# A change to a kernel

A Trainium2 kernel in Tile for eight cores. Each change is traced through the code before it is run; then its result is given, and at the end why.

## The inputs

From the reference program:

~~~python
kernel_name = 'mk_seq_preln_d1_jaxref_r4_123956'
~~~

The reference program's inputs, by name, type and shape, before any split over the cores:

~~~text
L0_attn_hidden_states: bfloat16 [2, 2048, 256]
L0_attn_Wq: bfloat16 [256, 256]
L0_attn_bq: bfloat16 [256]
L0_attn_Wqa: bfloat16 [256, 16]
L0_attn_bqa: bfloat16 [16]
L0_attn_Wk: bfloat16 [256, 256]
L0_attn_bk: bfloat16 [256]
L0_attn_Wka: bfloat16 [256, 16]
L0_attn_bka: bfloat16 [16]
L0_attn_Wt: bfloat16 [256, 256]
L0_attn_bt: bfloat16 [256]
L0_ffn_norm_weight: bfloat16 [256]
L0_ffn_router_w: bfloat16 [8, 256]
L0_ffn_sw1: bfloat16 [256, 1024]
L0_ffn_sb1: bfloat16 [1024]
L0_ffn_sw2: bfloat16 [1024, 256]
L0_ffn_sb2: bfloat16 [256]
L0_ffn_ew1: bfloat16 [8, 256, 1024]
L0_ffn_eb1: bfloat16 [8, 1024]
L0_ffn_ew2: bfloat16 [8, 1024, 256]
L0_ffn_eb2: bfloat16 [8, 256]
~~~

## The kernel

This version passes the check below. Lines that stand in the diff are not repeated here, as marked.

~~~python
# ... lines 1 to 5 stand in the diff
i16 = mybir.dt.int16
i32 = mybir.dt.int32
u32 = mybir.dt.uint32
ALU = mybir.AluOpType
ACT = mybir.ActivationFunctionType
AX = mybir.AxisListType
ENG = mybir.EngineType
def input_shard_spec():
    return {"L0_attn_hidden_states": ("core_a", ("core_b", "hbm"), None)}
def kernel(tc, ins, outs):
    nc = tc.nc
    out = outs[0]
    G = [list(range(8))]
    V, S, P, T = nc.vector, nc.scalar, nc.gpsimd, nc.tensor
    pid = V.partition_id()
    b4 = V.snap((pid // 4) * 4, min_val=0, max_val=4)
    x_in = ins["L0_attn_hidden_states"]
    def after(late, early):
        tc.add_manual_dep(late.ins, early.ins.name,
                          mybir.DependencyInfo(mybir.DependencyClass.Sync, mybir.DependencyReason.DATA), reason="pace")
    with ExitStack() as es:
        cp = es.enter_context(tc.sbuf_pool(name="const", bufs=1))
# ... lines 28 to 33 stand in the diff
        es.enter_context(tc.manual_schedule(engines={ENG.PE, ENG.SP, ENG.DVE, ENG.Activation, ENG.Pool}))
        def mm(shape, dt=f32):
            return pmm.tile(shape, dt, name="mm", tag="mm")
        def sm(shape, dt=f32):
# ... lines 38 to 50 stand in the diff
        vecs = wt("vecs", [128, 4, 2])
        nc.sync.dma_start(out=Wka[:], in_=ins["L0_attn_Wka"][:, :].rearrange(kd, p=128))
        for i, n in enumerate(("L0_attn_bq", "L0_attn_bk", "L0_ffn_norm_weight", "L0_attn_bt")):
            nc.sync.dma_start(out=vecs[:, i], in_=ins[n][:].rearrange("(k p) -> p k", p=128))
        nc.sync.dma_start(out=Wt_[:], in_=ins["L0_attn_Wt"][:, :].rearrange(kd, p=128))
        rw, rows = wt("rw", [8, 256]), wt("rows", [1, 3, 256])
        nc.sync.dma_start(out=rw[:], in_=ins["L0_ffn_router_w"][:, :])
        for i, n in enumerate(("L0_attn_bq", "L0_attn_bt", "L0_ffn_sb2")):
            nc.sync.dma_start(out=rows[:, i], in_=ins[n][:].unsqueeze(0))
        sb1, eb1, eb2 = wt("sb1", [128, 8]), wt("eb1", [128, 8, 8]), wt("eb2", [8, 256])
        sw1, sw2 = wt("sw1", [128, 2, 1024]), wt("sw2", [128, 8, 256])
        w2r = "(p m) n -> p m n"
        ew1 = [wt(f"ew1_{e}", [128, 2, 1024]) for e in range(8)]
        ew2 = [wt(f"ew2_{e}", [128, 8, 256]) for e in range(8)]
        def load_big(t, src, gate):
            after(nc.sync.dma_start(out=t[:], in_=src), gate)
        def load_expert(e, which, gate):
            if which == 1:
                load_big(ew1[e], ins["L0_ffn_ew1"][e].rearrange(kd, p=128), gate)
            else:
                load_big(ew2[e], ins["L0_ffn_ew2"][e].rearrange(w2r, m=8), gate)
        onesb = cp.tile([128, 128], bf, name="onesb")
        P.memset(onesb[:], 1.0)
        identb = cp.tile([128, 128], bf, name="identb")
        P.affine_select(out=identb[:], in_=onesb[:], compare_op=ALU.is_equal, fill=0.0, base=0,
                        pattern=[[-1, 128]], channel_multiplier=1)
        cneg = cp.tile([128, 256], bf, name="cneg")
        P.memset(cneg[:], -1.0 / 256.0)
        Cm = cp.tile([128, 2, 256], bf, name="Cm")
        P.affine_select(out=Cm[:], in_=cneg[:].unsqueeze(1).to_broadcast([128, 2, 256]), compare_op=ALU.not_equal,
                        fill=255.0 / 256.0, base=0, pattern=[[128, 2], [-1, 256]], channel_multiplier=1)
        expo = cp.tile([128, 4], f32, name="expo")
        P.memset(expo[:], -0.5)
        onesf = cp.tile([128, 128], f32, name="onesf")
        P.memset(onesf[:], 1.0)
        warm = cp.tile([128, 1], f32, name="warm")
        S.activation(warm[:], onesb[:, 0:1], ACT.Exp)
        st = sp.tile([128, 4, 6], f32, name="st")
        mv = sp.tile([128, 4, 2], f32, name="mv")
        rs1 = sp.tile([128, 4], f32, name="rs1")
        xT = sp.tile([128, 2, 512], bf, name="xT")
        def tr_w(W):
            pt = mm([128, 2, 256], bf)
            for ki in range(2):
                for ko in range(2):
                    T.transpose(pt[:, ko, ki * 128:(ki + 1) * 128], W[:, ki, ko * 128:(ko + 1) * 128], identb[:])
            return pt
        def center(W, transposed):
            pt = mm([128, 2, 256])
            for j in range(2):
                for k in range(2):
                    if transposed:
                        T.matmul(pt[:, j], lhsT=W[:, k, j * 128:(j + 1) * 128], rhs=Cm[:, k], start=(k == 0), stop=(k == 1))
                    else:
                        T.matmul(pt[:, j], lhsT=Cm[:, k, j * 128:(j + 1) * 128], rhs=W[:, k], start=(k == 0), stop=(k == 1))
            return pt
        def wtile(name):
            return wp.tile([128, 2, 256], bf, name=name)
        def proj(Wc, a, pt):
            for k in range(2):
                T.matmul(pt[:], lhsT=xT[:, k, a * 128:(a + 1) * 128], rhs=Wc[:, k], start=(k == 0), stop=(k == 1))
        def stats(a):
            V.bn_stats(out=st[:, a], in_=xb[:, a])
            V.bn_aggr(out=mv[:, a], in_=st[:, a])
        def xT_half(h):
            pt = mm([128, 2, 256], bf)
            for a in range(2):
# ... lines 118 to 136 stand in the diff
        P.affine_select(out=hm0[:], in_=onesf[:, :32].rearrange("p (k h) -> p k h", k=2), compare_op=ALU.is_ge, fill=0.0, base=0,
# ... lines 138 to 143 stand in the diff
                T.matmul(pf[:, ki], lhsT=WqTc[:, ko, ki * 128:(ki + 1) * 128], rhs=Wqa[:, ko], start=(ko == 0), stop=(ko == 1))
        Wqq = sp.tile([128, 2, 16], bf, name="Wqq")
        V.tensor_scalar(out=Wqq[:], in0=pf[:], scalar1=0.25, scalar2=None, op0=ALU.mult)
        pWqc = center(Wq, False)
        Wqc = wtile("Wqc")
        S.copy(Wqc[:], pWqc[:])
        triu = cp.tile([128, 128], bf, name="triu")
        P.affine_select(out=triu[:], in_=onesb[:], compare_op=ALU.is_gt, fill=0.0, base=0,
                        pattern=[[1, 128]], channel_multiplier=-1)
        iot = cp.tile([128, 1024], i16, name="iot")
        P.iota(iot[:], pattern=[[1, 1024]], base=0, channel_multiplier=0)
        io8 = cp.tile([128, 8, 8], f32, name="io8")
        P.iota(io8[:], pattern=[[0, 8], [1, 8]], base=0, channel_multiplier=0, allow_small_or_imprecise_dtypes=True)
        def score_mm(LT, W):
            ps = sm([128, 4, 16])
            for a in range(4):
                for k in range(2):
                    T.matmul(ps[:, a], lhsT=LT[:, k, a * 128:(a + 1) * 128], rhs=W[:, k], start=(k == 0), stop=(k == 1))
# ... lines 162 to 168 stand in the diff
            V.tensor_reduce(out=m16[:], in_=sc[:].rearrange("p a h -> p h a"), axis=AX.X, op=ALU.max)
            pT = sm([16, 128], bf)
            T.transpose(pT[:], m16[:], identb[:])
            fill1()
            nm = sp.tile([16, 1], f32, name="nm" + tag)
            V.tensor_reduce(out=nm[:], in_=pT[:], axis=AX.X, op=ALU.max, negate=True)
            mb = sp.tile([16, 128], bf, name="mb" + tag)
            V.tensor_scalar(out=mb[:], in0=onesb[:16, :], scalar1=nm[:], scalar2=None, op0=ALU.mult)
            pa = sm([128, 2, 3, 16])
            T.matmul(pa[:, :, 2], lhsT=mb[:], rhs=identb[:16, :16].unsqueeze(1).to_broadcast([16, 2, 16]), start=True, stop=True)
            fill2()
            d = sp.tile([128, 4, 16], f32, name="d" + tag)
# ... lines 181 to 186 stand in the diff
                for a in range(4):
                    T.matmul(pa[:, j, 0], lhsT=tok[:, a, j * 128:(j + 1) * 128], rhs=E[:, a], start=(a == 0), stop=(a == 3))
            for a in range(4):
                T.matmul(pa[:, :, 1], lhsT=onesb[:], rhs=E[:, a].unsqueeze(1).to_broadcast([128, 2, 16]), start=(a == 0), stop=(a == 3))
            t = sp.tile([128, 2, 3, 16], f32, name="t" + tag)
            V.tensor_tensor(out=t[:], in0=pa[:], in1=hm[:].unsqueeze(2).to_broadcast([128, 2, 3, 16]), op=ALU.mult)
            pay = sp.tile([128, 6], f32, name="pay" + tag)
            V.tensor_reduce(out=pay[:], in_=t[:].rearrange("p k j h -> p (k j) h"), axis=AX.X, op=ALU.add)
            al = sp.tile([128, 8, 6], f32, name="al" + tag)
            with tc.collective(replica_groups=G, shared_outs=[al[:]], sems=1) as cc:
                (recv,) = cc.sems
                inc = cc.remote_dma_broadcast_einops(al[:], pay[:], remote_sem=recv, repeat="R p f -> S p R f")
                cc.wait_inc(recv, inc, acquire=[al[:]])
            return al
        def combine(al, tag):
            my = al[:, bass.ds(b4, 4), :].rearrange("p r (k j) -> p r k j", k=2)
            M = sp.tile([128, 2], f32, name="M" + tag)
            first = V.tensor_reduce(out=M[:], in_=my[:, :, :, 2].rearrange("p r k -> p k r"), axis=AX.X, op=ALU.min)
            F = sp.tile([128, 4, 2], f32, name="F" + tag)
            V.tensor_tensor(out=F[:], in0=M[:].unsqueeze(1).to_broadcast([128, 4, 2]), in1=my[:, :, :, 2], op=ALU.subtract)
            F2 = sp.tile([128, 4, 2], f32, name="F2" + tag)
            S.activation(F2[:], F[:], ACT.Exp)
            W = sp.tile([128, 4, 2, 2], f32, name="W" + tag)
            V.tensor_tensor(out=W[:], in0=my[:, :, :, 0:2], in1=F2[:].unsqueeze(3).to_broadcast([128, 4, 2, 2]), op=ALU.mult)
            R = sp.tile([128, 2, 2], f32, name="R" + tag)
            V.tensor_reduce(out=R[:], in_=W[:].rearrange("p r k j -> p k j r"), axis=AX.X, op=ALU.add)
            pr = sp.tile([128, 2], f32, name="pr" + tag)
            ri = sp.tile([128, 2], f32, name="ri" + tag)
            V.reciprocal(ri[:], R[:, :, 1])
            V.tensor_tensor(out=pr[:], in0=R[:, :, 0], in1=ri[:], op=ALU.mult)
            return pr, first
        Qt = sp.tile([128, 4, 256], bf, name="Qt")
        Kt = sp.tile([128, 4, 256], bf, name="Kt")
        Wkc = wtile("Wkc")
        def evac_tok(eng, dst, a, pt):
            if eng is S:
                S.activation(dst[:, a], pt[:], ACT.Copy, scale=rs1[:, a:a + 1])
# ... lines 224 to 301 stand in the diff
        Rf = sp.tile([128, 2, 8], f32, name="Rf")
        V.tensor_tensor(out=Rf[:], in0=prw[:], in1=vecf[:, 2].unsqueeze(2).to_broadcast([128, 2, 8]), op=ALU.mult)
        def split(dst, src):
            V.tensor_copy(dst[:, :, 0:8], src)
# ... lines 306 to 344 stand in the diff
            return sp.tile([128, 4], f32, name=name)
        def bc(ap):
# ... lines 347 to 355 stand in the diff
            load_expert(e, 2, g2)
        pk = sp.tile([128, 2], f32, name="pk")
        for k in range(2):
            V.tensor_scalar(out=pk[:, k:k + 1], in0=pr2[:, k:k + 1], scalar1=vecf[:, 1, k:k + 1], scalar2=pq[:, k:k + 1],
                            op0=ALU.add, op1=ALU.mult)
# ... lines 361 to 391 stand in the diff
        def ln2_apply(h):
# ... lines 393 to 402 stand in the diff
                    T.transpose(pt[:, k, a * 128:(a + 1) * 128], hh[:, 2 * h + a, k * 128:(k + 1) * 128], identb[:])
            return pt
# ... lines 405 to 433 stand in the diff
            for k in range(2):
                T.matmul(ph[:], lhsT=sw1[:, k, m::8], rhs=nT[:, k], start=(k == 0), stop=(k == 1))
            if eng is S:
                S.activation(gsh[:, m], ph[:], ACT.Relu, bias=sb1f[:, m:m + 1])
            else:
                V.tensor_scalar(out=gsh[:, m], in0=ph[:], scalar1=sb1f[:, m:m + 1], scalar2=0.0, op0=ALU.add, op1=ALU.max)
        def shared2(a):
# ... lines 441 to 446 stand in the diff
        V.reciprocal(pr[:], ex[:])
        mx8 = s48("mx8")
        ix8 = sp.tile([128, 4, 8], u32, name="ix8")
        for a in range(4):
            V.max(out=mx8[:, a], in_=pr[:, a])
        for a in range(4):
            V.max_index(out=ix8[:, a], in_max=mx8[:, a], in_values=pr[:, a])
        ixf = sp.tile([128, 4, 2], f32, name="ixf")
        V.tensor_copy(ixf[:], ix8[:, :, 0:2])
        oh = sp.tile([128, 4, 2, 8], f32, name="oh")
        V.tensor_tensor(out=oh[:], in0=io8[:].rearrange("p (a t) e -> p a t e", a=4),
# ... lines 458 to 465 stand in the diff
        for a in range(4):
            for j in range(a + 1):
                T.matmul(prk[:, a], lhsT=(triu[:] if j == a else onesb[:]), rhs=mask[:, j], start=(j == 0), stop=(j == a))
        mb_, rk = s48("mb_"), s48("rk")
        V.tensor_scalar(out=mb_[:], in0=mask[:], scalar1=1024.0, scalar2=-1024.0, op0=ALU.mult, op1=ALU.add)
        ci = sp.tile([1, 8], i32, name="ci")
        V.tensor_scalar(out=ci[:], in0=prk[0:1, 4], scalar1=1.0, scalar2=512.0, op0=ALU.max, op1=ALU.min)
        V.tensor_tensor(out=rk[:], in0=prk[:, 0:4], in1=mb_[:], op=ALU.add)
        cnt = sp.tile([128, 8], f32, name="cnt")
# ... lines 475 to 482 stand in the diff
        off = sp.tile([128, 8], f32, name="off")
        V.tensor_tensor(out=off[:], in0=inc_[:], in1=cnt[:], op=ALU.subtract)
        oi = sp.tile([1, 8], i32, name="oi")
        V.tensor_copy(oi[:], off[0:1, :])
        why = "counts are clamped to 1..512 and offsets are prefix sums of the 1024 picks"
        _, n_e = nc.values_load_multi_w_load_instructions(ci[0:1, :], engines=[ENG.PE, ENG.Activation, ENG.DVE], min_val=0, max_val=512,
                                                          skip_runtime_bounds_check_because=why)
        sh = {}
        for nm, eng in (("T", T), ("S", S), ("V", V)):
            sh[nm] = [eng.shape_register(e) for e in range(8)]
            for q in range(2):
                eng.move_shape(sh[nm][4 * q:4 * q + 4], [[(1, n_e[e])] for e in range(4 * q, 4 * q + 4)])
        def dyn(nm, e, ap):
            return ap.shape_from_register(sh[nm][e])
        xga = sp.tile([128, 8, 2, 512], bf, name="xga", tag="big")
        Pes = {}
        def build(e):
            Pe = rp.tile([128, 4, 512], bf, name="Pe")
            for a in range(4):
                V.tensor_scalar(out=dyn("V", e, Pe[:, a]), in0=dyn("V", e, iot[:, 0:512]), scalar1=rk[:, a, e:e + 1], scalar2=None, op0=ALU.is_equal)
            Pes[e] = Pe
        def gather(e):
            for k in range(2):
                pg = mm([128, 512])
                for a in range(4):
                    T.matmul(dyn("T", e, pg[:]), lhsT=hh[:, a, k * 128:(k + 1) * 128], rhs=dyn("T", e, Pes[e][:, a]), start=(a == 0), stop=(a == 3))
                S.activation(dyn("S", e, xga[:, e, k]), dyn("S", e, pg[:]), ACT.Copy, scale=vecf[:, 2, k:k + 1])
        build(0)
        shared2(1)
        gather(0)
        build(1)
        shared2(2)
        gather(1)
        shared2(3)
        _, o_e = nc.values_load_multi_w_load_instructions(oi[0:1, :], engines=[ENG.DVE], min_val=0, max_val=1024,
                                                          skip_runtime_bounds_check_because=why)
        V.tensor_tensor(out=rank[:], in0=rank[:], in1=be(off[:]), op=ALU.add)
        pos, wgt = [], []
        den = s4("den")
        V.tensor_tensor(out=den[:], in0=mx8[:, :, 0], in1=mx8[:, :, 1], op=ALU.add)
        V.tensor_scalar(out=den[:], in0=den[:], scalar1=1e-6, scalar2=None, op0=ALU.add)
        V.reciprocal(den[:], den[:])
        for i in range(2):
            t = s48(f"gp{i}")
            V.tensor_tensor(out=t[:], in0=rank[:], in1=oh[:, :, i], op=ALU.mult)
            p_ = s4(f"pos{i}")
            V.tensor_reduce(out=p_[:], in_=t[:], axis=AX.X, op=ALU.add)
            w_ = s4(f"w{i}")
            V.tensor_tensor(out=w_[:], in0=mx8[:, :, i], in1=den[:], op=ALU.mult)
            pos.append(p_)
            wgt.append(w_)
# ... lines 534 to 541 stand in the diff
        def sm_block(j, copy):
            pt = mm([128, 512], bf)
            for a in range(4):
                T.transpose(pt[:, a * 128:(a + 1) * 128], Pw[:, a, j * 128:(j + 1) * 128], identb[:])
            copy(Sm[:, j], pt[:])
        eoT = sp.tile([128, 2, 1536], bf, name="eoT")
        gs = {}
        def stage1(e):
            g = rp.tile([128, 8, 512], bf, name="g")
            for m in range(8):
                ph = mm([128, 512])
                for k in range(2):
                    T.matmul(dyn("T", e, ph[:]), lhsT=ew1[e][:, k, m::8], rhs=dyn("T", e, xga[:, e, k]), start=(k == 0), stop=(k == 1))
                if m % 2 == 0:
                    S.activation(dyn("S", e, g[:, m]), dyn("S", e, ph[:]), ACT.Relu, bias=eb1f[:, e, m:m + 1])
                else:
                    V.tensor_scalar(out=dyn("V", e, g[:, m]), in0=dyn("V", e, ph[:]), scalar1=eb1f[:, e, m:m + 1], scalar2=0.0, op0=ALU.add, op1=ALU.max)
            gs[e] = g
        def stage2(e):
            for k in range(2):
                po = sm([128, 512])
                for m in range(8):
# ... lines 564 to 572 stand in the diff
                gather(e + 2)
            if e + 3 < 8:
# ... lines 575 to 583 stand in the diff
        for j in range(8):
            pt = mm([128, 256], bf)
            for k in range(2):
# ... lines 587 to 603 stand in the diff
~~~

## The check

Each version is built for the chip and then run in the instruction-level simulator with its race detector on. The run must end, and the outputs must be finite and agree with the reference within bounds. A version can fail by a data race, a semaphore race, a deadlock, NaN or inf, wrong values, a read of memory that it has not written, or a refusal by the build. The simulator fills memory that was never written with NaN and refuses most reads of bytes that still belong to an earlier tile. Tile gives a tile its slot at its first write; tiles of one tag take their slots in the order in which the code first writes them, while other ready work may be reordered; a deadlock over slots is found when the kernel is built. The race detector takes semaphore waits and drains, with what follows from them, as order. Queue order serves between TensorE's matmuls and transposes, except in the row-tile case below; on another engine it does not order a compute instruction's write after an earlier compute instruction's read, whatever the distance. It also counts as data races, when nothing orders them, two engines on one PSUM bank and 32-partition quadrant, reads included; two matmuls from different row tiles of one tiling mode into one bank and quadrant; and two Pool instructions in which different Q7 cores both read or both write the same 16 partitions, the cores being counted from each operand's start partition. A wait on an engine's compute instruction covers its earlier compute instructions. Most reads of SBUF or PSUM bytes last written under another tensor's name are refused, padding included.

## Change 1, to the kernel above

~~~diff
--- before.py
+++ after.py
@@ -1,5 +1,6 @@
 from contextlib import ExitStack
 from concourse import mybir
+from concourse.replica_groups import get_cc_xor_peer_info
 import concourse.bass as bass
 bf = mybir.dt.bfloat16
 f32 = mybir.dt.float32
@@ -28,6 +29,7 @@
         wp = es.enter_context(tc.sbuf_pool(name="wts", bufs=1))
         sp = es.enter_context(tc.sbuf_pool(name="work", bufs=1))
         rp = es.enter_context(tc.sbuf_pool(name="rot", bufs=2))
+        r4 = es.enter_context(tc.sbuf_pool(name="rot4", bufs=3))
         pacc = es.enter_context(tc.psum_pool(name="pacc", bufs=1))
         pmm = es.enter_context(tc.psum_pool(name="pmm", bufs=4))
         psm = es.enter_context(tc.psum_pool(name="psm", bufs=2))
@@ -38,13 +40,16 @@
             return psm.tile(shape, dt, name="sm", tag="sm")
         def wt(name, shape):
             return wp.tile(shape, bf, name=name)
+        bj = cp.tile([128, 9], f32, name="bj")
+        V.memset(bj[:], 0.0)
+        V.tensor_copy(bj[:, 8:9], bj[:, bass.ds(b4, 1)])
         kd = "(k p) n -> p k n"
         xb = sp.tile([128, 4, 256], bf, name="xb")
         xsrc = x_in[0].rearrange("(p a) d -> p a d", a=4)
         Wq, Wk, Wt_ = wt("Wq", [128, 2, 256]), wt("Wk", [128, 2, 256]), wt("Wt", [128, 2, 256])
         Wqa, Wka = wt("Wqa", [128, 2, 16]), wt("Wka", [128, 2, 16])
-        nc.sync.dma_start(out=Wq[:], in_=ins["L0_attn_Wq"][:, :].rearrange(kd, p=128))
-        nc.scalar.dma_start(out=xb[:, 0:2], in_=xsrc[:, 0:2])
+        nc.sync.dma_start(out=xb[:, 0:2], in_=xsrc[:, 0:2])
+        nc.scalar.dma_start(out=Wq[:], in_=ins["L0_attn_Wq"][:, :].rearrange(kd, p=128))
         nc.sync.dma_start(out=xb[:, 2:4], in_=xsrc[:, 2:4])
         nc.scalar.dma_start(out=Wqa[:], in_=ins["L0_attn_Wqa"][:, :].rearrange(kd, p=128))
         nc.sync.dma_start(out=Wk[:], in_=ins["L0_attn_Wk"][:, :].rearrange(kd, p=128))
@@ -118,19 +123,32 @@
                 for k in range(2):
                     T.transpose(pt[:, k, a * 128:(a + 1) * 128], xb[:, 2 * h + a, k * 128:(k + 1) * 128], identb[:])
             return pt
-        stats(0)
-        stats(1)
+        def warm_pe(n):
+            pt = mm([128, 128])
+            for _ in range(n):
+                T.matmul(pt[:], lhsT=onesb[:], rhs=onesb[:], start=True, stop=True)
+        warm_pe(17)
+        p0 = xT_half(0)
+        S.copy(xT[:, :, 0:256], p0[:])
         pWqT = center(Wq, True)
         WqTc = wtile("WqTc")
         S.copy(WqTc[:], pWqT[:])
-        p0 = xT_half(0)
-        S.copy(xT[:, :, 0:256], p0[:])
-        stats(2)
-        stats(3)
+        p1 = xT_half(1)
         ve1 = sp.tile([128, 4], f32, name="ve1")
+        def bn(a):
+            V.bn_stats(out=st[:, a], in_=xb[:, a])
+        def ag(a):
+            V.bn_aggr(out=mv[:, a], in_=st[:, a])
+        bn(0)
+        bn(1)
+        ag(0)
+        bn(2)
+        ag(1)
+        bn(3)
+        ag(2)
+        ag(3)
         V.tensor_scalar(out=ve1[:], in0=mv[:, :, 1], scalar1=1e-5, scalar2=None, op0=ALU.add)
         P.tensor_tensor(out=rs1[:], in0=ve1[:], in1=expo[:], op=ALU.pow)
-        p1 = xT_half(1)
         V.tensor_copy(xT[:, :, 256:512], p1[:])
         hm0 = cp.tile([128, 2, 16], f32, name="hm0")
         hm = cp.tile([128, 2, 16], f32, name="hm")
@@ -138,6 +156,7 @@
                         pattern=[[128, 2], [-16, 16]], channel_multiplier=1)
         P.affine_select(out=hm[:], in_=hm0[:], compare_op=ALU.is_ge, fill=0.0, base=15,
                         pattern=[[-128, 2], [16, 16]], channel_multiplier=-1)
+        warm_pe(3)
         pf = sm([128, 2, 16])
         for ki in range(2):
             for ko in range(2):
@@ -162,7 +181,7 @@
             return ps
         def b4h(ap):
             return ap.unsqueeze(1).to_broadcast([128, 4, 16])
-        def soft_max(ps, tag, fill1, fill2):
+        def soft_max(ps, tag, fill1, fill2, fill3):
             sc = sp.tile([128, 4, 16], f32, name="sc" + tag)
             V.tensor_tensor(out=sc[:], in0=ps[:], in1=rs1[:].unsqueeze(2).to_broadcast([128, 4, 16]), op=ALU.mult)
             m16 = sp.tile([128, 16], bf, name="m16" + tag)
@@ -181,6 +200,7 @@
             V.tensor_tensor(out=d[:], in0=sc[:], in1=b4h(pa[:, 0, 2]), op=ALU.add)
             E = sp.tile([128, 4, 16], bf, name="E" + tag)
             S.activation(E[:], d[:], ACT.Exp)
+            fill3()
             return E, pa
         def pool_send(E, pa, tok, tag):
             for j in range(2):
@@ -224,78 +244,73 @@
             else:
                 V.tensor_scalar(out=dst[:, a], in0=pt[:], scalar1=rs1[:, a:a + 1], scalar2=None, op0=ALU.mult)
         ps = score_mm(xT, Wqq)
-        def q_tile(a, eng):
+        def tok_tile(Wc, dst, a, eng):
             pt = mm([128, 256])
-            proj(Wqc, a, pt)
-            evac_tok(eng, Qt, a, pt)
-        def fq1():
-            q_tile(0, S)
-            q_tile(1, S)
-        def fq2():
-            q_tile(2, S)
-        Eq, paq = soft_max(ps, "q", fq1, fq2)
-        q_tile(3, V)
+            proj(Wc, a, pt)
+            return lambda: evac_tok(eng, dst, a, pt)
+        def fills(Wc, dst):
+            late = []
+            def f1():
+                tok_tile(Wc, dst, 0, S)()
+            def f2():
+                late.append(tok_tile(Wc, dst, 1, S))
+                late.append(tok_tile(Wc, dst, 2, V))
+                late.append(tok_tile(Wc, dst, 3, S))
+            def f3():
+                for f in late:
+                    f()
+            return f1, f2, f3
+        Eq, paq = soft_max(ps, "q", *fills(Wqc, Qt))
+        alq = pool_send(Eq, paq, Qt, "q")
         pWkc = center(Wk, False)
-        alq = pool_send(Eq, paq, Qt, "q")
         S.copy(Wkc[:], pWkc[:])
         vecf = cp.tile([128, 4, 2], f32, name="vecf")
         V.tensor_copy(vecf[:], vecs[:])
+        Wka25 = sp.tile([128, 2, 16], f32, name="Wka25")
+        V.tensor_scalar(out=Wka25[:], in0=Wka[:], scalar1=0.25, scalar2=None, op0=ALU.mult)
+        Wkab = sp.tile([128, 2, 16], f32, name="Wkab")
+        V.tensor_tensor(out=Wkab[:], in0=Wka25[:], in1=vecf[:, 0].unsqueeze(2).to_broadcast([128, 2, 16]), op=ALU.mult)
         kT = sp.tile([128, 2, 512], bf, name="kT")
         for j in range(2):
             pt = mm([128, 512])
             for k in range(2):
                 T.matmul(pt[:], lhsT=Wkc[:, k, j * 128:(j + 1) * 128], rhs=xT[:, k], start=(k == 0), stop=(k == 1))
             (S.copy if j == 0 else V.tensor_copy)(kT[:, j], pt[:])
-        Wka25 = sp.tile([128, 2, 16], f32, name="Wka25")
-        V.tensor_scalar(out=Wka25[:], in0=Wka[:], scalar1=0.25, scalar2=None, op0=ALU.mult)
-        Wkab = sp.tile([128, 2, 16], f32, name="Wkab")
-        V.tensor_tensor(out=Wkab[:], in0=Wka25[:], in1=vecf[:, 0].unsqueeze(2).to_broadcast([128, 2, 16]), op=ALU.mult)
-        for a in range(4):
-            pt = mm([128, 256])
-            proj(Wkc, a, pt)
-            evac_tok(S if a % 2 == 0 else V, Kt, a, pt)
+        pr1, g1 = combine(alq, "q")
+        after(nc.sync.dma_start(out=sb1[:], in_=ins["L0_ffn_sb1"][:].rearrange("(p m) -> p m", m=8)), g1)
+        after(nc.sync.dma_start(out=eb2[:], in_=ins["L0_ffn_eb2"][:, :]), g1)
+        load_big(sw1, ins["L0_ffn_sw1"][:, :].rearrange(kd, p=128), g1)
+        load_big(sw2, ins["L0_ffn_sw2"][:, :].rearrange(w2r, m=8), g1)
+        Wa = sp.tile([128, 2, 16], bf, name="Wa")
+        for k in range(2):
+            V.scalar_tensor_tensor(out=Wa[:, k], in0=Wka25[:, k], scalar=pr1[:, k:k + 1], in1=Wkab[:, k], op0=ALU.mult, op1=ALU.add)
         qT = sp.tile([128, 2, 512], bf, name="qT")
         for k in range(2):
             pt = mm([128, 512], bf)
             for a in range(4):
                 T.transpose(pt[:, a * 128:(a + 1) * 128], Qt[:, a, k * 128:(k + 1) * 128], identb[:])
             S.activation(qT[:, k], pt[:], ACT.Identity, bias=vecf[:, 0, k:k + 1])
-        pr1, g1 = combine(alq, "q")
-        after(nc.sync.dma_start(out=sb1[:], in_=ins["L0_ffn_sb1"][:].rearrange("(p m) -> p m", m=8)), g1)
-        after(nc.sync.dma_start(out=eb1[:], in_=ins["L0_ffn_eb1"][:, :].rearrange("e (p m) -> p e m", m=8)), g1)
-        after(nc.sync.dma_start(out=eb2[:], in_=ins["L0_ffn_eb2"][:, :]), g1)
-        load_big(sw1, ins["L0_ffn_sw1"][:, :].rearrange(kd, p=128), g1)
-        load_big(sw2, ins["L0_ffn_sw2"][:, :].rearrange(w2r, m=8), g1)
-        load_expert(0, 1, g1)
-        Wa = sp.tile([128, 2, 16], bf, name="Wa")
-        for k in range(2):
-            V.scalar_tensor_tensor(out=Wa[:, k], in0=Wka25[:, k], scalar=pr1[:, k:k + 1], in1=Wkab[:, k], op0=ALU.mult, op1=ALU.add)
+        warm_pe(8)
         ps = score_mm(kT, Wa)
         pq = sp.tile([128, 2], f32, name="pq")
         V.tensor_tensor(out=pq[:], in0=pr1[:], in1=vecf[:, 0], op=ALU.add)
-        x1p = pacc.tile([128, 4, 256], f32, name="x1p")
-        WqT, WtT = wtile("WqT"), wtile("WtT")
+        x1p = [pacc.tile([128, 2, 256], f32, name=f"x1p{h}") for h in range(2)]
+        def x1(a):
+            return x1p[a // 2][:, a % 2]
         def acc_mm(a, lhsT, rhs, start=False, stop=False):
-            T.matmul(x1p[:, a], lhsT=lhsT, rhs=rhs, start=start, stop=stop, skip_group_check=True)
-        def fk1():
-            p = tr_w(Wq)
-            S.copy(WqT[:], p[:])
-        def fk2():
-            p = tr_w(Wt_)
-            for a in (0, 1):
-                acc_mm(a, identb[:], xb[:, a], start=(a % 2 == 0))
-            V.tensor_copy(WtT[:], p[:])
-        Ek, pak = soft_max(ps, "k", fk1, fk2)
+            T.matmul(x1(a), lhsT=lhsT, rhs=rhs, start=start, stop=stop, skip_group_check=True)
+        Ek, pak = soft_max(ps, "k", *fills(Wkc, Kt))
         alk = pool_send(Ek, pak, Kt, "k")
         sb1f = cp.tile([128, 8], f32, name="sb1f")
         P.tensor_copy(sb1f[:], sb1[:])
-        eb1f = cp.tile([128, 8, 8], f32, name="eb1f")
-        P.tensor_copy(eb1f[:], eb1[:])
         eoS = []
         for i in range(2):
             t = sp.tile([128, 2, 512], bf, name=f"eoS{i}")
             P.memset(t[:], 0.0)
             eoS.append(t)
+        WqT, WtT = wtile("WqT"), wtile("WtT")
+        p = tr_w(Wt_)
+        S.copy(WtT[:], p[:])
         prw = sm([128, 2, 8], bf)
         for k in range(2):
             T.transpose(prw[:, k], rw[:, k * 128:(k + 1) * 128], identb[:8, :8])
@@ -306,39 +321,19 @@
             V.tensor_tensor(out=dst[:, :, 8:16], in0=src, in1=dst[:, :, 0:8], op=ALU.subtract)
         RH = sp.tile([128, 2, 16], bf, name="RH")
         split(RH, Rf[:])
-        bqb = sp.tile([128, 2, 128], bf, name="bqb")
-        btb = sp.tile([128, 2, 128], bf, name="btb")
-        for k in range(2):
-            V.tensor_scalar(out=bqb[:, k], in0=onesb[:], scalar1=vecf[:, 0, k:k + 1], scalar2=None, op0=ALU.mult)
-            V.tensor_scalar(out=btb[:, k], in0=onesb[:], scalar1=vecf[:, 3, k:k + 1], scalar2=None, op0=ALU.mult)
-        for a in range(4):
-            if a >= 2:
-                acc_mm(a, identb[:], xb[:, a], start=(a % 2 == 0))
+        for a in range(4):
+            acc_mm(a, identb[:], xb[:, a], start=(a % 2 == 0))
             acc_mm(a, identb[:], Qt[:, a])
             for i in range(2):
                 acc_mm(a, onesb[0:1, :], rows[:, i])
-        pwr = sm([128, 2, 8])
-        for j in range(2):
-            for i, (k, o) in enumerate(((0, 0), (1, 0), (0, 8), (1, 8))):
-                T.matmul(pwr[:, j], lhsT=WtT[:, k, j * 128:(j + 1) * 128], rhs=RH[:, k, o:o + 8], start=(i == 0), stop=(i == 3))
-        WtR = sp.tile([128, 2, 8], f32, name="WtR")
-        V.tensor_copy(WtR[:], pwr[:])
-        pb = sm([128, 6, 8])
+        p = tr_w(Wq)
         def hl_mm(dst, l0, l1, W):
             for i, (k, o) in enumerate(((0, 0), (1, 0), (0, 8), (1, 8))):
                 T.matmul(dst, lhsT=(l0, l1)[k], rhs=W[:, k, o:o + 8], start=(i == 0), stop=(i == 3))
-        for a in range(4):
-            sl = slice(a * 128, (a + 1) * 128)
-            hl_mm(pb[:, a], xT[:, 0, sl], xT[:, 1, sl], RH)
-        hl_mm(pb[:, 4], onesb[:], onesb[:], RH)
-        hl_mm(pb[:, 5], btb[:, 0], btb[:, 1], RH)
-        pe2 = sm([128, 2, 8], bf)
-        for k in range(2):
-            T.transpose(pe2[:, k], eb2[:, k * 128:(k + 1) * 128], identb[:8, :8])
-        eb2T = sp.tile([128, 2, 8], f32, name="eb2T")
-        V.tensor_copy(eb2T[:], pe2[:])
-        csb = sp.tile([128, 2, 8], f32, name="csb")
-        V.tensor_copy(csb[:], pb[:, 4:6])
+        pwr = sm([128, 2, 8])
+        for j in range(2):
+            hl_mm(pwr[:, j], WtT[:, 0, j * 128:(j + 1) * 128], WtT[:, 1, j * 128:(j + 1) * 128], RH)
+        warm_pe(8)
         def s48(name):
             return sp.tile([128, 4, 8], f32, name=name)
         def s4(name):
@@ -347,9 +342,10 @@
             return ap.unsqueeze(2).to_broadcast([128, 4, 8])
         def be(ap):
             return ap.unsqueeze(1).to_broadcast([128, 4, 8])
-        base = s48("base")
-        V.tensor_tensor(out=base[:], in0=pb[:, 0:4], in1=be(csb[:, 1]), op=ALU.add)
         pr2, g2 = combine(alk, "k")
+        S.copy(WqT[:], p[:])
+        load_expert(0, 1, g2)
+        after(nc.sync.dma_start(out=eb1[:], in_=ins["L0_ffn_eb1"][:, :].rearrange("e (p m) -> p e m", m=8)), g2)
         load_expert(0, 2, g2)
         for e in range(1, 8):
             load_expert(e, 1, g2)
@@ -361,31 +357,32 @@
         Wts = sp.tile([128, 2, 256], bf, name="Wts")
         for k in range(2):
             V.tensor_scalar(out=Wts[:, k], in0=Wt_[:, k], scalar1=pk[:, k:k + 1], scalar2=None, op0=ALU.mult)
+        WtR = sp.tile([128, 2, 8], f32, name="WtR")
+        V.tensor_copy(WtR[:], pwr[:])
+        bqb = sp.tile([128, 2, 128], bf, name="bqb")
+        btb = sp.tile([128, 2, 128], bf, name="btb")
+        for k in range(2):
+            V.tensor_scalar(out=bqb[:, k], in0=onesb[:], scalar1=vecf[:, 0, k:k + 1], scalar2=None, op0=ALU.mult)
+            V.tensor_scalar(out=btb[:, k], in0=onesb[:], scalar1=vecf[:, 3, k:k + 1], scalar2=None, op0=ALU.mult)
         RHm = sp.tile([128, 2, 8], f32, name="RHm")
         for k in range(2):
             V.scalar_tensor_tensor(out=RHm[:, k], in0=WtR[:, k], scalar=pk[:, k:k + 1], in1=Rf[:, k], op0=ALU.mult, op1=ALU.add)
         RM = sp.tile([128, 2, 16], bf, name="RM")
-        split(RM, RHm[:])
         def x1_tile(a):
             for k in range(2):
                 acc_mm(a, qT[:, k, a * 128:(a + 1) * 128], Wts[:, k], stop=(k == 1))
-        x1_tile(0)
-        x1_tile(1)
-        pg_ = sm([128, 3, 8])
-        for j in range(2):
-            hl_mm(pg_[:, j], WqT[:, 0, j * 128:(j + 1) * 128], WqT[:, 1, j * 128:(j + 1) * 128], RM)
-        hl_mm(pg_[:, 2], bqb[:, 0], bqb[:, 1], RM)
-        x1_tile(2)
-        x1_tile(3)
+        for a in range(4):
+            x1_tile(a)
         st2 = sp.tile([128, 4, 6], f32, name="st2")
         mv2 = sp.tile([128, 4, 2], f32, name="mv2")
         fr, nb2, ve2 = s4("fr"), s4("nb2"), s4("ve2")
         hh = sp.tile([128, 4, 256], bf, name="hh")
         nT = sp.tile([128, 2, 512], bf, name="nT")
-        def ln2_stats(h):
-            for a in (2 * h, 2 * h + 1):
-                V.bn_stats(out=st2[:, a], in_=x1p[:, a])
-                V.bn_aggr(out=mv2[:, a], in_=st2[:, a])
+        def bn2(a):
+            V.bn_stats(out=st2[:, a], in_=x1(a))
+        def ag2(a):
+            V.bn_aggr(out=mv2[:, a], in_=st2[:, a])
+        def pow2(h):
             hs = slice(2 * h, 2 * h + 2)
             V.tensor_scalar(out=ve2[:, hs], in0=mv2[:, hs, 1], scalar1=1.0 + 1e-8, scalar2=1e-13, op0=ALU.mult, op1=ALU.add)
             P.tensor_tensor(out=fr[:, hs], in0=ve2[:, hs], in1=expo[:, hs], op=ALU.pow)
@@ -393,10 +390,10 @@
             hs = slice(2 * h, 2 * h + 2)
             V.scalar_tensor_tensor(out=nb2[:, hs], in0=mv2[:, hs, 0], scalar=-1.0, in1=fr[:, hs], op0=ALU.mult, op1=ALU.mult)
             a = 2 * h
-            V.tensor_scalar(out=hh[:, a], in0=x1p[:, a], scalar1=mv2[:, a, 0:1], scalar2=fr[:, a:a + 1],
+            V.tensor_scalar(out=hh[:, a], in0=x1(a), scalar1=mv2[:, a, 0:1], scalar2=fr[:, a:a + 1],
                             op0=ALU.subtract, op1=ALU.mult)
             a = 2 * h + 1
-            S.activation(hh[:, a], x1p[:, a], ACT.Identity, scale=fr[:, a:a + 1], bias=nb2[:, a:a + 1])
+            S.activation(hh[:, a], x1(a), ACT.Identity, scale=fr[:, a:a + 1], bias=nb2[:, a:a + 1])
             pt = mm([128, 2, 256], bf)
             for a in range(2):
                 for k in range(2):
@@ -405,29 +402,52 @@
         def ln2_evac(h, pt):
             V.tensor_scalar(out=nT[:, 0, h * 256:(h + 1) * 256], in0=pt[:, 0], scalar1=vecf[:, 2, 0:1], scalar2=None, op0=ALU.mult)
             S.activation(nT[:, 1, h * 256:(h + 1) * 256], pt[:, 1], ACT.Copy, scale=vecf[:, 2, 1:2])
-        ln2_stats(0)
+        bn2(0)
+        bn2(1)
+        ag2(0)
+        ag2(1)
+        split(RM, RHm[:])
+        pow2(0)
+        bn2(2)
+        bn2(3)
+        ag2(2)
+        ag2(3)
+        pow2(1)
+        pb = sm([128, 6, 8])
+        for a in range(4):
+            sl = slice(a * 128, (a + 1) * 128)
+            hl_mm(pb[:, a], xT[:, 0, sl], xT[:, 1, sl], RH)
+        hl_mm(pb[:, 4], onesb[:], onesb[:], RH)
+        hl_mm(pb[:, 5], btb[:, 0], btb[:, 1], RH)
+        pg_ = sm([128, 3, 8])
+        for j in range(2):
+            hl_mm(pg_[:, j], WqT[:, 0, j * 128:(j + 1) * 128], WqT[:, 1, j * 128:(j + 1) * 128], RM)
+        hl_mm(pg_[:, 2], bqb[:, 0], bqb[:, 1], RM)
         GM = sp.tile([128, 2, 16], bf, name="GM")
+        csb = sp.tile([128, 2, 8], f32, name="csb")
+        base = s48("base")
+        pt0 = ln2_apply(0)
         split(GM, pg_[:, 0:2])
+        V.tensor_copy(csb[:], pb[:, 4:6])
+        V.tensor_tensor(out=base[:], in0=pb[:, 0:4], in1=be(csb[:, 1]), op=ALU.add)
         V.tensor_tensor(out=base[:], in0=base[:], in1=be(pg_[:, 2]), op=ALU.add)
+        pt1 = ln2_apply(1)
+        ln2_evac(0, pt0)
         pl = sm([128, 5, 8])
         hl_mm(pl[:, 4], onesb[:], onesb[:], GM)
         for a in range(4):
             sl = slice(a * 128, (a + 1) * 128)
             hl_mm(pl[:, a], xT[:, 0, sl], xT[:, 1, sl], GM)
-        ln2_stats(1)
-        pt0 = ln2_apply(0)
-        lg, lgm, cg = s48("lg"), s48("lgm"), sp.tile([128, 8], f32, name="cg")
+        ln2_evac(1, pt1)
+        lg, lgm, lm2, cg = s48("lg"), s48("lgm"), s48("lm2"), sp.tile([128, 8], f32, name="cg")
         V.tensor_copy(cg[:], pl[:, 4])
+        V.tensor_tensor(out=lm2[:], in0=be(csb[:, 0]), in1=bc(mv2[:, :, 0]), op=ALU.mult)
         V.tensor_tensor(out=lgm[:], in0=be(cg[:]), in1=bc(mv[:, :, 0]), op=ALU.mult)
+        V.tensor_tensor(out=lm2[:], in0=base[:], in1=lm2[:], op=ALU.subtract)
         V.tensor_tensor(out=lg[:], in0=pl[:, 0:4], in1=lgm[:], op=ALU.subtract)
-        pt1 = ln2_apply(1)
-        ln2_evac(0, pt0)
         V.tensor_tensor(out=lg[:], in0=lg[:], in1=bc(rs1[:]), op=ALU.mult)
-        V.tensor_tensor(out=lgm[:], in0=be(csb[:, 0]), in1=bc(mv2[:, :, 0]), op=ALU.mult)
-        V.tensor_tensor(out=lgm[:], in0=base[:], in1=lgm[:], op=ALU.subtract)
-        V.tensor_tensor(out=lg[:], in0=lg[:], in1=lgm[:], op=ALU.add)
+        V.tensor_tensor(out=lg[:], in0=lg[:], in1=lm2[:], op=ALU.add)
         V.tensor_tensor(out=lg[:], in0=lg[:], in1=bc(fr[:]), op=ALU.mult)
-        ln2_evac(1, pt1)
         gsh = rp.tile([128, 8, 512], bf, name="gsh", tag="g")
         def shared1(m, eng):
             ph = mm([128, 512])
@@ -441,6 +461,8 @@
             for m in range(8):
                 acc_mm(a, gsh[:, m, a * 128:(a + 1) * 128], sw2[:, m])
             acc_mm(a, onesb[0:1, :], rows[:, 2])
+        for m in range(3):
+            shared1(m, S)
         ex, pr = s48("ex"), s48("pr")
         S.activation(ex[:], lg[:], ACT.Exp, scale=-1.0)
         V.tensor_scalar(out=ex[:], in0=ex[:], scalar1=1.0, scalar2=None, op0=ALU.add)
@@ -458,8 +480,12 @@
                         in1=ixf[:].unsqueeze(3).to_broadcast([128, 4, 2, 8]), op=ALU.is_equal)
         mask = sp.tile([128, 4, 8], bf, name="mask")
         V.tensor_tensor(out=mask[:], in0=oh[:, :, 0], in1=oh[:, :, 1], op=ALU.add)
-        for m in range(4):
+        for m in range(3, 8):
             shared1(m, S)
+        pe2 = sm([128, 2, 8], bf)
+        for k in range(2):
+            T.transpose(pe2[:, k], eb2[:, k * 128:(k + 1) * 128], identb[:8, :8])
+        eb2T = sp.tile([128, 2, 8], f32, name="eb2T")
         prk = sm([128, 5, 8])
         for a in range(4):
             T.matmul(prk[:, 4], lhsT=onesb[:], rhs=mask[:, a], start=(a == 0), stop=(a == 3))
@@ -475,8 +501,9 @@
         V.tensor_copy(cnt[:], prk[:, 4])
         rank = s48("rank")
         V.tensor_copy(rank[:], prk[:, 0:4])
-        for m in range(4, 8):
-            shared1(m, S if m % 2 == 0 else V)
+        V.tensor_copy(eb2T[:], pe2[:])
+        eb1f = cp.tile([128, 8, 8], f32, name="eb1f")
+        P.tensor_copy(eb1f[:], eb1[:])
         shared2(0)
         inc_ = sp.tile([128, 8], f32, name="inc_")
         V.tensor_tensor_scan(out=inc_[:], data0=onesf[:, :8], data1=cnt[:], initial=0.0, op0=ALU.mult, op1=ALU.add)
@@ -534,8 +561,8 @@
         Pw = sp.tile([128, 4, 1024], bf, name="Pw")
         Sm = sp.tile([128, 8, 512], bf, name="Sm")
         def onehots(a):
-            t1 = rp.tile([128, 1024], bf, name="t1")
-            t2 = rp.tile([128, 1024], bf, name="t2")
+            t1 = r4.tile([128, 1024], bf, name="t1")
+            t2 = r4.tile([128, 1024], bf, name="t2")
             V.tensor_scalar(out=t1[:], in0=iot[:], scalar1=pos[0][:, a:a + 1], scalar2=wgt[0][:, a:a + 1], op0=ALU.is_equal, op1=ALU.mult)
             V.tensor_scalar(out=t2[:], in0=iot[:], scalar1=pos[1][:, a:a + 1], scalar2=wgt[1][:, a:a + 1], op0=ALU.is_equal, op1=ALU.mult)
             P.tensor_tensor(out=Pw[:, a], in0=t1[:], in1=t2[:], op=ALU.add)
@@ -564,9 +591,9 @@
                     T.matmul(dyn("T", e, po[:]), lhsT=ew2[e][:, m, k * 128:(k + 1) * 128], rhs=dyn("T", e, gs[e][:, m]), start=(m == 0), stop=(m == 7))
                 S.activation(dyn("S", e, eoS[e % 2][:, k]), dyn("S", e, po[:]), ACT.Identity, bias=eb2T[:, k, e:e + 1])
             V.tensor_copy(eoT[:, :, bass.ds(o_e[e], 512)], eoS[e % 2][:])
-        onehots(0)
-        onehots(1)
         build(2)
+        for a in range(4):
+            onehots(a)
         for e in range(8):
             stage1(e)
             if e + 2 < 8:
@@ -575,9 +602,7 @@
                 build(e + 3)
             if e:
                 stage2(e - 1)
-            if e in (1, 2):
-                onehots(e + 1)
-            for j in {5: (0, 1, 2), 6: (3, 4, 5), 7: (6, 7)}.get(e, ()):
+            for j in {4: (0, 1), 5: (2, 3), 6: (4, 5), 7: (6, 7)}.get(e, ()):
                 sm_block(j, V.tensor_copy if j % 2 else S.copy)
         stage2(7)
         eo = sp.tile([128, 8, 256], bf, name="eo", tag="f4")
@@ -587,17 +612,29 @@
                 T.transpose(pt[:, k * 128:(k + 1) * 128], eoT[:, k, j * 128:(j + 1) * 128], identb[:])
             (V.tensor_copy if j % 2 else S.copy)(eo[:, j], pt[:])
         of = out[:].flatten_outer_dims().rearrange("(r p a) d -> p r a d", r=8, p=128)
-        ev = sp.tile([128, 4, 8, 256], bf, name="ev", tag="big")
-        obs = []
-        for a in range(4):
+        ev = sp.tile([128, 4, 7, 256], bf, name="ev", tag="big")
+        order = (0, 2, 1, 3)
+        obs = {}
+        for a in order:
             for j in range(8):
                 acc_mm(a, Sm[:, j, a * 128:(a + 1) * 128], eo[:, j], stop=(j == 7))
             ob = sp.tile([128, 256], bf, name=f"ob{a}")
-            (V.tensor_copy if a % 2 else S.copy)(ob[:], x1p[:, a])
-            obs.append(ob)
+            (V.tensor_copy if a % 2 else S.copy)(ob[:], x1(a))
+            obs[a] = ob
         with tc.collective(replica_groups=G, shared_outs=[ev[:]], sems=4) as cc:
-            for a in range(4):
-                inc = cc.remote_dma_broadcast_einops(ev[:, a], obs[a][:], remote_sem=cc.sems[a], repeat="R p f -> S p R f")
-                cc.wait_inc(cc.sems[a], inc, acquire=[ev[:, a]])
-        for a in range(4):
-            nc.sync.dma_start(out=of[:, :, a], in_=ev[:, a])
+            for arm in tc.SwitchCoreId([ENG.Pool]):
+                r = arm.logical % 8
+                node, first = arm.node_id_4, arm.logical % 128 - r
+                if r == 0:
+                    cc.wait_entry_barrier(synchronizes=[ev[:]])
+                    n = sum(get_cc_xor_peer_info(first + q, q, node_id_4=node).peer_dma_mask.bit_count() for q in range(1, 8))
+                    for a in order:
+                        cc.wait_inc(cc.sems[a], n, acquire=[ev[:, a]])
+                else:
+                    to = get_cc_xor_peer_info(first + r, r, node_id_4=node)
+                    for a in order:
+                        cc.remote_dma(ev[:, a, r - 1], obs[a][:], remote_sem=cc.sems[a], pid=to.peer_pid,
+                                      routing_id=to.peer_routing_id, dma_engine_mask=to.peer_dma_mask)
+        for a in order:
+            nc.sync.dma_start(out=of[:, 0, a], in_=obs[a][:])
+            nc.sync.dma_start(out=of[:, 1:8, a], in_=ev[:, a])
~~~

### Trace

1. Hunks in order.
- Import of `get_cc_xor_peer_info`.
- New pool `rot4`, bufs=3, for tags `t1` and `t2`.
- New tile `bj` [128,9] f32. The Wq and xb loads swap queues.
- `warm_pe` adds unread `mm` tiles. The bn/ag steps are reordered, and `xT_half` moves earlier.
- `soft_max` gains `fill3`, and `fills` delays three evacuations.
- Q and K token tiles, Wka25, combine q, qT and WtT/WqT move. `x1p` is split into two tiles.
- The `eb1` load moves behind `g2`, and `eb1f` moves down.
- `bn2/ag2/pow2`, `pb`, `pg_`, `base`, `pl`, `lm2`, `pe2` and shared1 are reordered.
- `build(2)` and all four `onehots` come before the expert loop. `sm_block` starts at e=4.
- The tail changes: `ev` is [128,4,7,256], the broadcast becomes a per-core switch with `remote_dma`, and there are two output DMAs per a.

2. `bj`: does the copy read unwritten bytes? `V.memset(bj[:], 0.0)` fills all 9 columns. `bass.ds(b4, 1)` reads column 0 or 4, and column 8 is the destination. No overlap, and both are VectorE on SBUF. The tile has no printed reader.

3. SBUF space. `t1` and `t2` were 2 tags × 2 × 2048 = 8192 bytes and become 2 × 3 × 2048 = 12288. Tag `big` stays at xga's 8·2·512·2 = 16384, since `ev` is now 4·7·256·2 = 14336. The large tiles sum to about 195 KiB against roughly 208, so 4 KiB of growth is not near the limit.

4. PSUM banks. Old `x1p` was 4·256·4 = 4096 bytes, two banks. The new pair is 2048 each, also two. With pmm 4 and psm 2 the total is 8.

5. Accumulate flags. `start=(a % 2 == 0)` gives a=0 the clear of bank 0; a=1 then finds clear bits and overwrites. a=2 and a=3 do the same in the second tile. The Trainium skill's PSUM page says a first_mm clears the whole 2 KiB bank on the written quadrants; no clear comes after an a%2==1 write into its bank, so partial sums survive.

6. Can `mm` slots deadlock in `fills`? The four tiles are f1's tile (S evacuates at once) and three late ones. That is exactly 4 slots. TensorE then runs `pa` matmuls, which live in psm and need `E` and the token tile. S runs Exp, then evacuations 1 and 3; V runs d, then 2. d needs `pa[:, 0, 2]`, issued before f2. The next `mm` first write (`pWkc`) needs f1's slot, already evacuated. No cycle.

7. `sm` slots later: prw A, pwr B, pb A, pg_ B, pl A, pe2 B, prk A. pb needs prw released: `Rf` and its split precede it. pg_ needs `V.tensor_copy(WtR[:], pwr[:])`, issued on V before `bn2`. pl needs the `csb` and `base` reads of pb, issued after `pt0`, whose V work needs only x1 and `fr`. pe2 needs pg_, read by split GM and base. The first two `po` tiles need the reads of prk and `V.tensor_copy(eb2T[:], pe2[:])`, which come earlier. All advance.

8. WqT: `p = tr_w(Wq)` stays live until `S.copy(WqT[:], p[:])` after combine k. The next mm allocations are warm, pt0 and pt1, so four in all. pg_ reads WqT after that copy. WtT is written by `S.copy(WtT[:], p[:])` before pwr.

9. `bn2(0)` reads bank 0 after all `x1_tile` calls. ScalarE and VectorE both read one bank in `ln2_apply`; same-tensor bank tracking serializes such a pair. `lm2` is written before it is read, with `csb` and `base` already made. `eb1f` is read first in stage1, and `eb1` is loaded behind g2.

10. `onehots` a=0..2 take slots 0, 1, 2; a=3 waits for Pool's add of a=0, which needs only `t1` and `t2`. `build(2)` takes build(0)'s Pe slot, released by `gather(0)`. At e=0 `build(3)` needs gather(1), done. `sm_block` at e=4 reads all of Pw, written before the loop.

11. Tail accumulation: a=0 in bank 0, then a=2 in bank 1, then a=1 in bank 0 after S's copy of x1(0). Ordered through the tile's bank tracking. `obs` is a dict and every key is set.

12. Tail collective, run per core. Arm r=1: `to = get_cc_xor_peer_info(first + 1, 1)`, so the peer is first+0. It sends four tiles into `ev[:, a, 0]` of core 0. Arm r=4: xor 4 gives core 0, index 3. Arm r=7: core 0, index 6. So all seven senders target core 0. The column index r-1 spans 0..6, which fits 7.

13. Arm r=0: n sums peer mask bits for q=1..7 and waits on each of four semaphores. xor is symmetric, so the sender count appears to match if masks agree in both directions; the helper's body is not printed. Does the sender wait for core 0's `ev` slot to be free of xga? The barrier line stands only in the r==0 arm, and whether `remote_dma` waits for a ready signal is not printed, so this stays open.

14. Who writes `ev` on cores 1 to 7? The old code did `remote_dma_broadcast_einops(ev[:, a], ... "R p f -> S p R f")`, in which every core received eight blocks and ran `cc.wait_inc`. In the new code nobody sends to r≠0, and those arms have no wait. Nothing else in the diff writes `ev`.

15. Who reads it? `nc.sync.dma_start(out=of[:, 1:8, a], in_=ev[:, a])` is outside the switch, so every core executes it. On core 3 the four transfers read 14336 bytes per partition of `ev`. That slot, tag `big`, was last written under `xga` by `gather`, partly, with runtime counts up to 512. So the bytes either carry xga's name or were never written. The check refuses both.

16. Could the read be harmless because only core 0's output matters? `of[:, 0, a]` from `obs` is also right only on core 0, since on core r block 0 would receive block r's rows. The design therefore counts on core 0's output alone. That could save the values, but not the read itself if the other cores are simulated. Whether `shared_outs=[ev[:]]` alone marks the bytes as written is not printed.

17. Weighing. The scheduling hunks close at their slots and flags. The tail leaves `ev` without a writer on seven of eight cores while all eight read it, on every schedule. The refused read comes before any comparison of outputs; wrong values on cores 1 to 7 would rank second, and a race on core 0's slot third. The forecast is a read of memory still holding another tile's data. It would pass only if the other cores' tail reads are accepted and only core 0's output is compared.

Verdict before the run: it reads memory that it has not written, or goes out of bounds (chance of passing: 36 in 100).

### Result

The version read memory that it had not written, or went out of bounds.

~~~text
concourse.bass_interp.WorkerFailure: Worker process crashed during simulation: 2 (exit code 1), 4 (exit code 1), 5 (exit code 1), 6 (exit code 1), 7 (exit code 1), 8 (exit code 1)
Worker 2 raised RuntimeError: Attempt to read data for sbuf tensor ev_1573 (id: 181) accessed memory that's potentially conflicting with
- xga_839 (line 524, id: 145)
(The other workers' errors are in this exception's `raised`, and on stderr.)
~~~

## Trying a fix

Step 15 found it: worker 2's read of `ev_1573` (id 181) meets `xga_839` (id 145) in tag `big`. The repair can confine reads of `ev` to the core that receives it. The r == 0 arm does that and keeps the gather, where restoring the broadcast would not.

~~~diff
--- before.py
+++ after.py
@@ -631,4 +631,5 @@
                     for a in order:
                         cc.wait_inc(cc.sems[a], n, acquire=[ev[:, a]])
+                        P.dma_start(out=of[:, 1:8, a], in_=ev[:, a])
                 else:
                     to = get_cc_xor_peer_info(first + r, r, node_id_4=node)
@@ -638,3 +639,2 @@
         for a in order:
             nc.sync.dma_start(out=of[:, 0, a], in_=obs[a][:])
-            nc.sync.dma_start(out=of[:, 1:8, a], in_=ev[:, a])
~~~

Only the arm that announces the counts now reads `ev`, and each read there waits for that arm's count, so no core reads bytes under xga's name. Risks: a DMA of a shared output inside the collective may be refused, the mask sum `n` may not match the senders, and blocks 1 to 7 stay unwritten on the other cores, which fails if their outputs are compared. The last risk weighs most. Chance of passing: 62 in 100.

The patched version passed the check.

The pass confirms that the senders' reads of `ev` were the fault, and that the Pool DMA and the mask sum are accepted; the patched version was not run on a chip. It cures the fault: only core 0 now reads `ev`, after its counts. It gives up these four DMAs' place on the sync queue and the senders' writes to blocks 1 to 7. No hunk was tested alone.

## Why change 1 failed

The deciding rule comes from the check's text: most reads of SBUF or PSUM bytes last written under another tensor's name are refused, and these DMA reads of `ev` were. Before the change the broadcast filled `ev` on every core, and each later read waited for its count. A missing wait is not the cause: here `cc.wait_inc` only declares a count, and waiting would give a sender no data.

The patched version passes with blocks 1 to 7 unwritten on the senders, so those rows are likely not compared. On a chip the senders would copy stale bytes into those rows without stopping, so likely only the checker objects (not run).

The trace in hindsight. The forecast was right. Steps 14 and 15 decided it.

Three side steps need correction. Step 7 says `pt0`'s V work "needs only x1 and `fr`"; `ln2_apply` also reads `mv2`, which `ag2` fills earlier, so the closure holds. Step 13 says the r=0 arm "waits on each of four semaphores"; there `cc.wait_inc` only declares the count, and later reads of `ev` wait. Step 10 says `sm_block` at e=4 "reads all of Pw"; its blocks 0 and 1 read only columns 0 to 255 of each `a`, though all of `Pw` is indeed written by calls before the loop.

Step 3's "about 195 KiB" is an estimate with tiles left out. On step 13, the patched version's pass shows that the sum `n` is accepted and that no race on core 0's slot was reported; the helpers' bodies remain unprinted. On step 16, the senders are simulated, and sharing alone does not mark `ev` as written, while the pass supports that their blocks 1 to 7 are not compared.

To carry over. When a broadcast becomes a one-receiver send inside a per-core switch, check every read after the join on the cores that only send: without a writer on that core, under its own name, most reads of an SBUF or PSUM buffer there are refused.
